# A change to a kernel

A Trainium2 kernel in raw Bass. Each change is traced through the code before it is run; then its result is given, and at the end why.

## The inputs

From the reference program:

~~~python
kernel_name = 'mk_prb_d1_jaxref_r8_8176f8'
_drawn_inputs = setup_inputs
def setup_inputs(seed: int=0):
    np.random.seed(seed)
    _w = jnp.asarray
    def _L0_attn_setup():
        import jax, jax.numpy as jnp
        import numpy as np
        B, S, D, H, DH = (4, 256, 128, 16, 64)
        SCALE = 1.0 / DH ** 0.5
        LN_EPS = 1e-05
        def _layer_norm(x, gamma, beta):
            mu = jnp.mean(x, axis=-1, keepdims=True)
            var = jnp.mean(jnp.square(x - mu), axis=-1, keepdims=True)
            return gamma * (x - mu) * jax.lax.rsqrt(var + LN_EPS) + beta
        key = jax.random.key(seed)
        ks = jax.random.split(key, 5)
        h = jax.random.normal(ks[0], (B, S, D), dtype=jnp.float32)
        Wq = SCALE * jax.random.normal(ks[1], (D, H * DH), dtype=jnp.float32)
        Wk = SCALE * jax.random.normal(ks[2], (D, H * DH), dtype=jnp.float32)
        Wv = SCALE * jax.random.normal(ks[3], (D, H * DH), dtype=jnp.float32)
        Wo = SCALE * jax.random.normal(ks[4], (H * DH, D), dtype=jnp.float32)
        gamma = jnp.ones((D,), dtype=jnp.float32)
        beta = jnp.zeros((D,), dtype=jnp.float32)
        return {'h': h, 'Wq': Wq, 'Wk': Wk, 'Wv': Wv, 'Wo': Wo, 'gamma': gamma, 'beta': beta}
    _L0_attn_in = _L0_attn_setup()
    def _L0_ffn_setup():
        import jax, jax.numpy as jnp
        import numpy as np
        D_MODEL, D_FF, N_EXPERTS, TOP_K = (128, 256, 8, 2)
        B, S = (2, 256)
        key = jax.random.key(seed)
        ks = jax.random.split(key, 6)
        sd = 1.0 / np.sqrt(D_MODEL)
        sf = 1.0 / np.sqrt(D_FF)
        return {'x': jax.random.normal(ks[0], (B, S, D_MODEL), jnp.float32), 'router_w': jax.random.normal(ks[1], (N_EXPERTS, D_MODEL), jnp.float32) * sd, 'gate_w': jax.random.normal(ks[2], (N_EXPERTS, D_MODEL, D_FF), jnp.float32) * sd, 'gate_b': jnp.zeros((N_EXPERTS, D_FF), jnp.float32), 'up_w': jax.random.normal(ks[3], (N_EXPERTS, D_MODEL, D_FF), jnp.float32) * sd, 'up_b': jnp.zeros((N_EXPERTS, D_FF), jnp.float32), 'down_w': jax.random.normal(ks[4], (N_EXPERTS, D_FF, D_MODEL), jnp.float32) * sf, 'down_b': jnp.zeros((N_EXPERTS, D_MODEL), jnp.float32)}
    _L0_ffn_in = _L0_ffn_setup()
    _d = {'L0_attn_h': _L0_attn_in['h'], 'L0_attn_Wq': _L0_attn_in['Wq'], 'L0_attn_Wk': _L0_attn_in['Wk'], 'L0_attn_Wv': _L0_attn_in['Wv'], 'L0_attn_Wo': _L0_attn_in['Wo'], 'L0_attn_gamma': _L0_attn_in['gamma'], 'L0_attn_beta': _L0_attn_in['beta'], 'L0_ffn_router_w': _L0_ffn_in['router_w'], 'L0_ffn_gate_w': _L0_ffn_in['gate_w'], 'L0_ffn_gate_b': _L0_ffn_in['gate_b'], 'L0_ffn_up_w': _L0_ffn_in['up_w'], 'L0_ffn_up_b': _L0_ffn_in['up_b'], 'L0_ffn_down_w': _L0_ffn_in['down_w'], 'L0_ffn_down_b': _L0_ffn_in['down_b']}
    _x0 = _d['L0_attn_h']
    _d['L0_attn_h'] = jax.random.normal(jax.random.fold_in(jax.random.key(seed), 1), (4, 512, 128), dtype=_x0.dtype)
    del _x0
    return _d
def setup_inputs(seed=0):
    import zlib
    import numpy as np
    out = dict(_drawn_inputs(seed))
    spreads = {'L0_attn_gamma': (1.0, 0.2),
     'L0_attn_beta': (0.0, 0.1),
     'L0_ffn_gate_b': (0.0, 0.339),
     'L0_ffn_up_b': (0.0, 0.336),
     'L0_ffn_down_b': (0.0, 0.1)}
    factors = {}
    for name, (base, spread) in spreads.items():
        noise = np.random.default_rng([zlib.crc32(name.encode()), seed]).standard_normal(out[name].shape)
        drawn = base * np.exp(spread * noise) if base else spread * noise
        out[name] = jnp.asarray(drawn.astype(out[name].dtype))
    for name, factor in factors.items():
        out[name] = (out[name] * factor).astype(out[name].dtype)
    return out
~~~

## The kernel

This version passes the check below. Parts that the changes do not touch are left out, as marked.

~~~python
from contextlib import ExitStack
import concourse.bass as bass
from concourse import mybir
ALU = mybir.AluOpType
ACT = mybir.ActivationFunctionType
AX = mybir.AxisListType
F32 = mybir.dt.float32
F32R = mybir.dt.float32r
I32 = mybir.dt.int32
U32 = mybir.dt.uint32
P = 128
B, S, D = 4, 512, 128
T = B * S
NT = T // P
TB = S // P
DH = 64
NP = 8
E = 8
F = 256
NF = F // P
TILES = 39
GROUPS = 10
# ... lines 23 to 35 stand in the diff
        def sem(name):
            return ctx.enter_context(nc.semaphore(name))
        ident = sb("ident", [P, P])
        ones = sb("ones", [P, P])
        ones_r = sb("ones_r", [P, P], F32R)
        pick = sb("pick", [P, TB])
        rest = sb("rest", [P, NT, D])
        xn = sb("xn", [P, NT, ROW])
        acc = sb("acc", [P, 3 * TB, D])
        gb = sb("gb", [P, 2, D])
        prob = sb("prob", [P, NT, E])
# ... lines 47 to 65 left out
        own = sb("own", [P, 2, E])
        sel = sb("sel", [P, 2, 4 * GROUPS])
        sel_r = sb("sel_r", [P, 4 * GROUPS], F32R)
        table = sb("table", [1, 4 * GROUPS], I32)
        pos = sb("pos", [P, 2, NT], U32)
        slot_cols = sb("slot_cols", [P, 2, NT, 2])
        wcol = sb("wcol", [P, 4 * GROUPS])
        home = sb("home", [P, 4 * GROUPS], U32)
# ... lines 74 to 81 stand in the diff
        v_now = sb("v_now", [P, TB, NP * P])
        k_hi = sb("k_hi", [P, 2, S], F32R)
        k_lo = sb("k_lo", [P, 2, S], F32R)
        q_hi = sb("q_hi", [P, 2, S], F32R)
        q_lo = sb("q_lo", [P, 2, S], F32R)
        shift = sb("shift", [P, 2, S], F32R)
        q_top = sb("q_top", [P, 2, P])
        psums = sb("psums", [P, 3, 2, S])
# ... lines 90 to 101 left out
        wqk_hi = nc.alloc_sbuf_tensor_at("wqk_hi", [P, 2, NP * P], F32R, offset=top - 4 * 16384)
        wqk_lo = nc.alloc_sbuf_tensor_at("wqk_lo", [P, 2, NP * P], F32R, offset=top - 4 * 16384 + 8192)
        xt_hi = nc.alloc_sbuf_tensor_at("xt_hi", [P, T], F32R, offset=top - 16384)
        xt_lo = nc.alloc_sbuf_tensor_at("xt_lo", [P, T], F32R, offset=top - 8192)
# ... lines 106 to 108 left out
        y_in = nc.alloc_sbuf_tensor_at("y_in", [P, 2, NT, D], F32, offset=top - 2 * 16384)
# ... lines 110 to 119 left out
        wqk = raw[:, 0:2 * NP * P].rearrange("p (a n) -> p a n", a=2)
        wv_in = raw[:, 2 * NP * P:3 * NP * P]
        zeros = psums[:, 2, :, :].rearrange("p h s -> p (h s)")[:, 0:4 * ROW].rearrange("p (k f) -> p k f", k=4)
        psum = ctx.enter_context(nc.psum_tensor("psum", [P, 8, 512], F32))
        sc_bank = 0
        k_bank, q_bank, v_bank, share_bank, o_bank, den_bank = 0, 1, 2, 3, 6, 7
        turned = psum[:, 4, 0:P]
        turn_bank = 5
# ... lines 128 to 134 stand in the diff
        const_made = sem("const_made")
        pick_made = sem("pick_made")
        wv_rounded = sem("wv_rounded")
        wv_split = sem("wv_split")
        wqk_rounded = sem("wqk_rounded")
        w_split = sem("w_split")
        w_split_all = sem("w_split_all")
        stat_step = sem("stat_step")
        var_ready = sem("var_ready")
        var_log = sem("var_log")
        root_ready = sem("root_ready")
        root_step = sem("root_step")
        scale_ready = sem("scale_ready")
        xn_ready = sem("xn_ready")
        xt_turned = sem("xt_turned")
        xt_hi_ready = sem("xt_hi_ready")
        xt_lo_ready = sem("xt_lo_ready")
# ... lines 152 to 157 stand in the diff
        route_step = sem("route_step")
        shifted = sem("shifted")
        marked = sem("marked")
        picked = sem("picked")
        exp_ready = sem("exp_ready")
        den_kept = sem("den_kept")
        weight_ready = sem("weight_ready")
        slots_ready = sem("slots_ready")
        counted = sem("counted")
        counts_kept = sem("counts_kept")
        table_ready = sem("table_ready")
        table_summed = sem("table_summed")
        table_kept = sem("table_kept")
        placed = sem("placed")
        weight_put = sem("weight_put")
# ... lines 173 to 178 stand in the diff
        bias_rounded = sem("bias_rounded")
        bias_split = sem("bias_split")
        qk_ready = sem("qk_ready")
        hi_ready = sem("hi_ready")
        lo_ready = sem("lo_ready")
        top_scores = sem("top_scores")
        top_ready = sem("top_ready")
        top_turned = sem("top_turned")
# ... lines 187 to 217 left out
        beta_added = sem("beta_added")
# ... lines 219 to 223 left out
        out_ready = sem("out_ready")
        stored = sem("stored")
        UNITS = NP * B
        LAST = UNITS - 1
        FIRST = [(t, 0) for t in range(TB)]
        def slices(u):
# ... lines 230 to 233 left out
            b, j = (u - 1) // NP, (u - 1) % NP
            if j < TB:
                return [(TB * b + j, 1, v_bank)] if b else []
            return [(TB * (b + 1) + j - TB, 0, v_bank)] if b + 1 < B else []
        def slices_before(u):
            return len(FIRST) + sum(len(slices(i)) for i in range(u))
        def bank_of_share(u):
            return share_bank if u + 4 < UNITS else k_bank
# ... lines 242 to 245 left out
        def att(b):
            tiles = slice(TB * b, TB * b + TB)
            return acc[:, tiles, :] if b < B - 1 else xn[:, tiles, 0:D]
        def att_tile(t):
            return acc[:, t, :] if t < (B - 1) * TB else xn[:, t, 0:D]
        def scatter_plan():
            order = [(b, slot, t) for b, slot in ((3, 0), (2, 0), (3, 1), (0, 0), (2, 1), (1, 0), (0, 1), (1, 1))
# ... lines 253 to 257 left out
        def _(pe):
            def turn(b, bank):
                for k in range(TB):
                    pe.wait_ge(xn_ready, TB * b + k + 1)
                    mm = pe.transpose(psum[:, bank, P * k:P * k + P], xn[:, TB * b + k, 0:D], ident[:, :])
                mm.then_inc(xt_turned, 1)
            def turn_rows():
                pe.wait_ge(rows_loaded, 48)
                pe.transpose(psum[:, share_bank, 64:64 + E], rows[:, :], ident[0:E, 0:E])
                for a in range(2):
                    mm = pe.matmul(psum[:, share_bank, 128 + D * a:128 + D * a + D], ones[0:1, :], grow[:, a, :],
                                   start=True, stop=True)
                mm.then_inc(rows_turned, 1)
            def project_v(t, half, bank):
                cols, tok = slice(512 * half, 512 * half + 512), slice(P * t, P * t + P)
                o = psum[:, bank, :]
                pe.matmul(o, xt_hi[:, tok], wv_hi[:, cols], start=True, stop=False)
                pe.matmul(o, xt_hi[:, tok], wv_lo[:, cols], start=False, stop=False)
                pe.matmul(o, xt_lo[:, tok], wv_hi[:, cols], start=False, stop=True).then_inc(v_ready, 1)
# ... lines 277 to 287 stand in the diff
                tok, cols = slice(S * b, S * b + S), slice(P * pair, P * pair + P)
                if pair == 0:
                    pe.wait_ge(*((xt_lo_ready, b + 1) if u else (xt_hi_ready, 1)))
                if u == 0:
                    pe.wait_ge(w_split, 2)
                if u == 2:
                    pe.wait_ge(w_split_all, 1)
                for which, bank in ((1, k_bank), (0, q_bank)):
                    o = psum[:, bank + 2 if u == 1 else bank, :]
                    pe.matmul(o, wqk_hi[:, which, cols], xt_hi[:, tok], start=True, stop=False)
                    pe.matmul(o, wqk_lo[:, which, cols], xt_hi[:, tok], start=False, stop=False)
                    if u == 0 and which:
                        pe.wait_ge(xt_lo_ready, 1)
                    pe.matmul(o, wqk_hi[:, which, cols], xt_lo[:, tok], start=False, stop=True).then_inc(qk_ready, 1)
            def scores_for_max(u, qt):
# ... lines 303 to 307 left out
                for h in range(2):
                    of = slice(DH * h, DH * h + DH)
                    mm = pe.matmul(psum[:, mx_bank(qt) + h, :], q_hi[of, par, P * qt:P * qt + P], k_hi[of, par, :],
                                   start=True, stop=True)
                mm.then_inc(top_scores, 1)
# ... lines 313 to 315 left out
            def scores(u, kt):
                par, keys = u % 2, slice(P * kt, P * kt + P)
                for n, (of_k, of_q) in enumerate(((k_hi, q_hi), (k_lo, q_hi), (k_hi, q_lo))):
                    for h in range(2):
                        of = slice(DH * h, DH * h + DH)
                        pe.matmul(psum[:, sc_bank + 2 * (kt % 2) + h, :], of_k[of, par, keys], of_q[of, par, :],
                                  start=(n == 0), stop=False)
            def scores_shift(u, kt):
                for h in range(2):
                    of = slice(DH * h, DH * h + DH)
                    mm = pe.matmul(psum[:, sc_bank + 2 * (kt % 2) + h, :], ones_r[of, :], shift[of, u % 2, :],
                                   start=False, stop=True)
                mm.then_inc(scores_ready, 1)
            def values(u, kt):
                pair, par = u % NP, u % 2
                o = psum[:, last_o_bank if last(u) else o_bank, :]
                for h in range(2):
                    at = P * pair + DH * h
                    mm = pe.matmul(o[DH * h:DH * h + DH, :], v_now[:, kt, at:at + DH],
                                   probs[:, par, kt, h, :], start=(kt == 0), stop=(kt == TB - 1))
                if kt == TB - 1:
                    mm.then_inc(pv_done, 1)
            def denominators(u):
                pe.wait_ge(sums_ready, u + 1)
                o = psum[:, last_den_bank if last(u) else den_bank, :]
                for h in range(2):
                    mm = pe.matmul(o[DH * h:DH * h + DH, :], ones[:, 0:DH], psums[:, u % 2, h, :],
                                   start=True, stop=True)
                mm.then_inc(den_ready, 1)
            def output_share(u, bank):
                pe.wait_ge(o_ready, u + 1)
                for t in range(TB):
                    mm = pe.matmul(psum[:, bank, P * t:P * t + P], o_norm[:, P * t:P * t + P],
                                   wo_sb[:, u % NP, :], start=True, stop=True)
                mm.then_inc(wo_ready, 1)
            def last_shares():
                pe.wait_ge(o_ready, LAST)
                pe.wait_ge(added, LAST - 1)
                for t in range(TB):
                    pe.matmul(psum[:, t, 0:D], o_norm[:, P * t:P * t + P], wo_sb[:, (LAST - 1) % NP, :],
                              start=True, stop=False)
                for t in range(TB):
                    if t % 2 == 0:
                        pe.wait_ge(o_ready, LAST + 1 + t // 2)
                    pe.matmul(psum[:, t, 0:D], o_raw[:, 1, P * t:P * t + P], wo_sb[:, LAST % NP, :],
                              start=False, stop=True).then_inc(wo_ready, 1)
            def unit(u):
                more = u + 1 < UNITS
                for kt in range(TB):
# ... lines 365 to 370 left out
                    if kt == 1:
# ... lines 372 to 375 left out
                        if u == 1:
                            pe.wait_ge(rows_kept, 3)
# ... lines 378 to 387 left out
                    if more:
                        if kt == 0:
                            if 3 <= u <= 5:
                                pe.wait_ge(xt_lo_ready, u - 1)
                            if u == 2 or 6 <= u <= 8:
                                pe.wait_ge(logits_kept, u - 4 if u > 2 else 1)
# ... lines 394 to 410 left out
                for n, (t, half, bank) in enumerate(slices(u)):
# ... lines 412 to 414 left out
                    project_v(t, half, bank)
# ... lines 416 to 424 left out
                if u == 1:
                    pe.wait_ge(rows_kept, 3)
                    route_logits(0, turn_bank)
                if 2 <= u <= 4:
                    turn(u - 1, turn_bank)
                if 5 <= u <= 7:
                    route_logits(u - 4, turn_bank)
# ... lines 432 to 441 left out
            def count_slots():
                pe.wait_ge(slots_ready, 1)
                chosen = routed[:, 3, :, :].rearrange("p t e -> p (t e)")
                pe.matmul(psum[:, turn_bank, 0:P], upper_ones[:, :], chosen, start=True, stop=True)
                pe.matmul(psum[:, turn_bank, P:2 * P], ones[:, :], chosen, start=True, stop=True).then_inc(counted, 1)
            def sum_table():
                pe.wait_ge(table_ready, 1)
                pe.matmul(psum[0:1, turn_bank, 0:4 * GROUPS], whose_r[:, :], sel_r[:, :], start=True, stop=True)\
                  .then_inc(table_summed, 1)
            def turn_group(g):
# ... lines 452 to 454 left out
                for k in range(4):
                    mm = pe.transpose(psum[:, in_bank, P * k:P * k + P], xs_in[:, g % 2, k, 0:D], ident[:, :])
                mm.then_inc(xs_turned, 1)
            def gate_up(i, e):
                g, o = i // 4, psum[:, gate_bank + i % 2, :]
                tok = slice(P * (i % 4), P * (i % 4) + P)
# ... lines 461 to 467 left out
                pe.matmul(o, xst_hi[:, g % 2, tok], of_hi, start=True, stop=False)
                pe.matmul(o, xst_hi[:, g % 2, tok], of_lo, start=False, stop=False)
                pe.matmul(o, xst_lo[:, g % 2, tok], of_hi, start=False, stop=False)
# ... lines 471 to 478 left out
            def turn_hidden(i):
# ... lines 480 to 482 left out
                for c in range(NF):
                    mm = pe.transpose(psum[:, hid_bank, P * c:P * c + P], hid[:, P * c:P * c + P], ident[:, :])
                mm.then_inc(hid_turned, 1)
            def down(i, e):
                pe.wait_ge(hid_kept, i + 1)
                for c in range(NF):
                    mm = pe.matmul(psum[:, y_bank + i % 4, 0:D], hid_t[:, i % 2, P * c:P * c + P],
                                   wd[c][:, bass.ds(e, 1), :].rearrange("p n d -> p (n d)"),
                                   start=False, stop=(c == NF - 1))
                mm.then_inc(down_ready, 1)
# ... lines 493 to 514 left out
            keep_warm(WARM)
            turn(0, turn_bank)
            keep_warm(FILL)
# ... lines 518 to 541 left out
        def _(act):
            def inverse_root(b):
                g = slice(TB * b, TB * b + TB)
# ... lines 545 to 548 left out
            def norm(b):
                act.wait_ge(scale_ready, b)
                for t in range(TB * b, TB * b + TB):
                    act.activation(xn[:, t, 0:D], rest[:, t, :], ACT.Identity, bias=small[:, 3, t:t + 1],
                                   scale=small[:, 2, t:t + 1]).then_inc(xn_ready, 1)
            def base_inverse_root(b):
                g = slice(TB * b, TB * b + TB)
                act.wait_ge(base_var, b + 1)
                act.activation(small[:, 5, g], small[:, 4, g], ACT.Ln).then_inc(base_log, 1)
                act.wait_ge(base_log, b + 1)
                act.activation(small[:, 6, g], small[:, 5, g], ACT.Exp, scale=-0.5).then_inc(base_root, 1)
            def round_w(e):
                act.wait_ge(w_loaded[e % 2], 32 * (e // 2) + 32)
# ... lines 562 to 571 stand in the diff
                act.wait_ge(xt_turned, b + 1)
                act.activation(xt_hi[:, S * b:S * b + S], psum[:, bank, :], ACT.Copy).then_inc(xt_hi_ready, 1)
            def keep_v(n, t, half, bank):
# ... lines 575 to 584 stand in the diff
                act.activation(k_hi[:, par, :], psum[:, k_bank + first, :], ACT.Copy).then_inc(hi_ready, 1)
                act.wait_ge(qk_ready, 2 * u + 2)
                act.activation(q_hi[:, par, :], psum[:, q_bank + first, :], ACT.Copy).then_inc(hi_ready, 1)
            def copy_output(u):
                act.wait_ge(pv_done, u + 1)
                act.activation(o_raw[:, u % 2, :], psum[:, o_bank, :], ACT.Copy).then_inc(o_copied, 1)
            def guess_inverse(u):
                act.wait_ge(den_ready, u + 1)
                if last(u):
# ... lines 594 to 597 left out
            def exponent(u, kt):
                act.wait_ge(scores_ready, 4 * u + kt + 1)
                bank = sc_bank + 2 * (kt % 2)
                act.activation(probs[:, u % 2, kt, :, :], psum[:, bank:bank + 2, :], ACT.Exp, scale=SCALE)\
                   .then_inc(probs_ready, 1)
            def unit(u):
# ... lines 604 to 609 left out
                for kt in range(TB):
                    exponent(u, kt)
                if u + 2 < UNITS:
                    upper(u + 2)
                for n, (t, half, bank) in enumerate(slices(u)):
                    if n:
                        keep_rows()
                    keep_v(slices_before(u) + n, t, half, bank)
# ... lines 618 to 623 stand in the diff
                    act.wait_ge(bias_split, 1)
                if u >= 1:
                    guess_inverse(u - 1)
                if u == HOST - 1:
                    round_group(0)
# ... lines 629 to 638 stand in the diff
                    inverse_root(u)
# ... lines 640 to 647 stand in the diff
                       .then_inc(counts_kept, 1)
                    act.activation(scan[:, 0, 8:, :].rearrange("p t e -> p (t e)"), psum[:, turn_bank, P:2 * P], ACT.Copy)\
                       .then_inc(counts_kept, 1)
                if u == 18:
                    act.wait_ge(table_summed, 1)
                    act.activation(table[:, :], psum[0:1, turn_bank, 0:4 * GROUPS], ACT.Copy).then_inc(table_kept, 1)
            def silu(i):
                act.wait_ge(gate_ready, i + 1)
# ... lines 656 to 658 left out
            def keep_hidden(i):
# ... lines 660 to 662 left out
                act.activation(hid_t[:, i % 2, :], psum[:, hid_bank, 0:2 * P], ACT.Copy).then_inc(hid_kept, 1)
            def round_group(g):
                act.wait_ge(xs_turned, g + 1)
                if g >= 2:
                    act.wait_ge(gate_ready, 4 * g - 4)
                act.activation(xst_hi[:, g % 2, :], psum[:, in_bank, :], ACT.Copy).then_inc(xst_hi_ready, 1)
            def experts():
                for i in range(TILES + 1):
                    if i < TILES:
                        silu(i)
                    if i % 4 == 1 and i // 4 + 1 < GROUPS:
                        round_group(i // 4 + 1)
# ... lines 675 to 689 stand in the diff
                unit(u)
            copy_output(LAST - 1)
            guess_inverse(LAST)
            base_inverse_root(B - 1)
        @block.vector
        def _(dve):
            step = 0
            def variances(b):
                nonlocal step
                dve.wait_ge(x_loaded[b], 16)
                for t in range(TB * b, TB * b + TB):
                    dve.bn_stats(stats[:, t, :], rest[:, t, :]).then_inc(stat_step, 1)
# ... lines 702 to 707 left out
                g = slice(TB * b, TB * b + TB)
                dve.tensor_scalar(small[:, 0, g], mv[:, g, 1], EPS, None, ALU.add).then_inc(var_ready, 1)
            def roots(b):
                nonlocal step
                dve.wait_ge(root_ready, b + 1)
                g = slice(TB * b, TB * b + TB)
# ... lines 714 to 722 left out
            def norm(b):
                for t in range(TB * b, TB * b + TB):
                    dve.scalar_tensor_tensor(out=xn[:, t, 0:D], in0=rest[:, t, :], scalar=mv[:, t, 0:1],
                                             in1=small[:, 2, t:t + 1].to_broadcast([P, D]),
                                             op0=ALU.subtract, op1=ALU.mult).then_inc(xn_ready, 1)
            def lower_xt(b, bank):
                dve.wait_ge(xt_hi_ready, b + 1)
                dve.tensor_tensor(xt_lo[:, S * b:S * b + S], psum[:, bank, :],
# ... lines 731 to 738 stand in the diff
                dve.wait_ge(hi_ready, 2 * u + 2 - which)
                dve.tensor_tensor(lo[:, par, :], psum[:, bank, :], hi[:, par, :].bitcast(F32), ALU.subtract)\
                   .then_inc(lo_ready, 1)
            def maximum(u, qt):
                dve.wait_ge(top_scores, 4 * u + qt + 1)
                tops = q_top[:, u % 2, :].rearrange("p (h t) -> p h t", h=2)
                dve.tensor_reduce(tops[:, :, qt], psum[:, mx_bank(qt):mx_bank(qt) + 2, :], AX.X, ALU.max)\
                   .then_inc(top_ready, 1)
# ... lines 747 to 757 left out
            def invert_more(u):
                dve.wait_ge(inv_ready, 2 * u + 1)
                dve.scalar_tensor_tensor(out=inv_den[:, :], in0=inv_den[:, :], scalar=2.0, in1=guess[:, :],
                                         op0=ALU.subtract, op1=ALU.mult).then_inc(inv_ready, 1)
            def unit(u):
                more = u + 1 < UNITS
                if u == HOST:
                    experts()
                if more:
# ... lines 767 to 773 stand in the diff
                    lower(u + 2, 0)
                if more:
                    set_shift(u + 1)
                if u == 0:
                    keep_router_rest()
                if u >= 2:
                    add_share(u - 2, bank_of_share(u - 2))
                if u >= 1:
                    invert(u - 1)
# ... lines 783 to 788 stand in the diff
                    keep_weights(0)
                    lower_group(0)
                if u in (10, 18, 26):
                    base_variances((u - 10) // 8)
                if u == 8:
                    dve.wait_ge(logits_kept, B)
                    dve.tensor_reduce(per_token[:, 0, :], prob[:, :, :], AX.X, ALU.max).then_inc(marked, 1)
                if 9 <= u <= 11:
# ... lines 797 to 802 left out
            def add_share(u, bank):
                b = u // NP
# ... lines 805 to 807 left out
                if u == NP * (B - 1):
                    for slot in range(2):
                        dve.wait_ge(scattered[b][slot], 16 * TB)
                so_far = att(b) if u % NP else xn[:, TB * b:TB * b + TB, 0:D]
                dve.tensor_tensor(att(b), so_far, psum[:, bank, :].rearrange("p (t d) -> p t d", t=TB),
                                  ALU.subtract).then_inc(added, 1)
            done = 0
            def base_variances(b):
                nonlocal done
                g = slice(TB * b, TB * b + TB)
                dve.wait_ge(added, NP * b + NP)
# ... lines 819 to 826 left out
            def base_roots(first, last):
                nonlocal done
                g = slice(TB * first, TB * last + TB)
# ... lines 830 to 839 left out
            def centre(t):
                dve.scalar_tensor_tensor(out=att_tile(t), in0=att_tile(t), scalar=mv[:, t, 0:1], in1=gb[:, 0, :],
                                         op0=ALU.subtract, op1=ALU.mult).then_inc(scaled, 1)
            def finish(t):
                dve.wait_ge(scaled, t + 1)
                dve.scalar_tensor_tensor(out=rest[:, t, :], in0=att_tile(t), scalar=small[:, 6, t:t + 1],
                                         in1=rest[:, t, :], op0=ALU.mult, op1=ALU.add).then_inc(out_ready, 1)
            def sum_y(b):
                dve.wait_ge(y_loaded[b], 32)
                dve.wait_ge(beta_added, B)
                part = rest[:, TB * b:TB * b + TB, :]
                for slot in range(2):
                    if slot:
                        dve.wait_ge(y_summed, 2 * (B - 1 - b) + 1)
                    elif b < B - 1:
                        dve.wait_ge(out_ready, TB * b + TB)
                    dve.tensor_tensor(part, part, y_in[:, slot, TB * b:TB * b + TB, :], ALU.add).then_inc(y_summed, 1)
            def last_norm():
# ... lines 858 to 860 left out
                for half in range(2):
                    cols = slice(256 * half, 256 * half + 256)
                    dve.tensor_tensor(o_raw[:, 1, cols], psum[:, last_o_bank, cols], inv_den[:, cols], ALU.mult)\
                       .then_inc(o_ready, 1)
            def last_rows():
                first, done_at = (B - 1) * TB, done
                g = slice(first, NT)
                def add(t):
                    dve.wait_ge(wo_ready, LAST + t)
                    dve.tensor_tensor(att_tile(first + t), att_tile(first + t), psum[:, t, 0:D], ALU.subtract)\
# ... lines 871 to 890 left out
                dve.wait_ge(base_root, B)
                half, root, product = (small[:, n, g] for n in (4, 6, 7))
                dve.scalar_tensor_tensor(out=product, in0=half, scalar=-0.5, in1=root, op0=ALU.mult, op1=ALU.mult)\
# ... lines 894 to 903 left out
            def lower_group(g):
                dve.wait_ge(xst_hi_ready, g + 1)
                dve.tensor_tensor(xst_lo[:, g % 2, :], psum[:, in_bank, :], xst_hi[:, g % 2, :].bitcast(F32),
                                  ALU.subtract).then_inc(xst_lo_ready, 1)
# ... lines 908 to 925 left out
            def experts():
                base_roots(0, 2)
                for i in range(TILES + 2):
# ... lines 929 to 933 left out
                    if i >= 2:
                        keep_y(i - 2)
                    if 5 <= i < 17:
                        centre(i - 5)
                    if i == 17:
                        dve.wait_ge(beta_added, B)
                    if 17 <= i < 29:
                        finish(i - 17)
# ... lines 942 to 952 stand in the diff
            dve.wait_ge(pick_made, 2)
            for t in range(TB):
                maximum(0, t)
            lower(1, 1)
            set_shift(0)
            lower(1, 0)
            for u in range(UNITS):
                unit(u)
# ... lines 961 to 965 left out
        def _(pool):
# ... lines 967 to 989 left out
            def norm_scales(b):
                g = slice(TB * b, TB * b + TB)
# ... lines 992 to 1004 left out
            def split(e):
                pool.wait_ge(w_rounded, e + 1)
                pool.tensor_tensor(w_lo[:, e, :], stage[:, e % 2, :], w_hi[:, e, :].bitcast(F32), ALU.subtract)\
# ... lines 1008 to 1021 left out
            logit, power, slot0, slot1 = prob[:, :, :], routed[:, 2, :, :], routed[:, 0, :, :], routed[:, 1, :, :]
# ... lines 1023 to 1025 left out
            def mark_first():
                pool.wait_ge(marked, 1)
                pool.tensor_tensor(routed[:, 0, :, :], logit, spread(best), ALU.subtract).then_inc(shifted, 1)
# ... lines 1029 to 1031 left out
            def first_slot():
                pool.wait_ge(marked, 2)
                pool.wait_ge(exp_ready, 1)
                ordered(pool.tensor_tensor(slot0, chosen, spread(mark), ALU.subtract))
# ... lines 1036 to 1038 left out
            def mark_second():
                pool.wait_ge(marked, 3)
                ordered(pool.tensor_tensor(chosen, chosen, spread(second), ALU.subtract))
                ordered(pool.tensor_scalar(chosen, chosen, 0.0, None, ALU.is_equal))
                pool.tensor_tensor(chosen, chosen, first_of, ALU.mult).then_inc(picked, 1)
            def second_slot():
                pool.wait_ge(marked, 4)
                ordered(pool.tensor_tensor(slot1, chosen, spread(mark), ALU.subtract))
# ... lines 1047 to 1051 left out
            def count_up():
# ... lines 1053 to 1058 left out
                ordered(pool.tensor_tensor(filled[:, :, :], scan[:, 0, NT + 7, :].unsqueeze(2).to_broadcast([P, E, NT]),
                                           steps128[:, :].unsqueeze(1).to_broadcast([P, E, NT]), ALU.subtract))
# ... lines 1061 to 1082 left out
            def tell_tiles():
# ... lines 1084 to 1089 left out
                pool.tensor_tensor(sel_r[:, :], sel[:, 0, :], sel[:, 1, :], ALU.subtract).then_inc(table_ready, 1)
            def set_weights(b):
                g = slice(TB * b, TB * b + TB)
                pool.wait_ge(scattered[b][0], 16 * TB)
                pool.tensor_scalar(xn[:, g, D:], slot_cols[:, 1, g, :], 0.0, None, ALU.add).then_inc(weight_put, 1)
            def scatter(b, slot, t):
                if slot == 0 and t == 3 * TB:
                    pool.wait_ge(placed, 1)
                    pool.wait_ge(zeroed, 16 * GROUPS)
                if slot == 1 and t % TB == 0:
                    set_weights(b)
                    pool.wait_ge(weight_put, (3, 4, 2, 1)[b])
                pool.indirect_dma_start(out=xs[:, :], out_offset=bass.IndirectOffsetOnAxis(ap=pos[:, slot, t:t + 1], axis=0),
                                        in_=xn[:, t, :], in_offset=None).then_inc(scattered[b][slot], 16)
# ... lines 1104 to 1110 left out
            def extra(u):
# ... lines 1112 to 1128 left out
                if 17 <= u <= HOST - 2:
                    for b, slot, t in scatter_plan()[u - 17]:
                        scatter(b, slot, t)
            def add_beta():
                pool.wait_ge(xn_ready, NT)
                for b in range(B):
                    part = rest[:, TB * b:TB * b + TB, :]
                    pool.tensor_tensor(part, part, gb[:, 1, :].unsqueeze(1).to_broadcast([P, TB, D]), ALU.add)\
                        .then_inc(beta_added, 1)
# ... lines 1138 to 1145 left out
            pool.wait_ge(zeros_made, 1)
            pool.memset(zeros[:, :, D + 1], float(4 * T)).then_inc(zeros_made, 1)
            pool.wait_ge(const_made, 5)
            pool.tensor_tensor(pick[:, :], ident[:, 0:TB], ident[:, DH:DH + TB], ALU.add).then_inc(pick_made, 1)
            pool.wait_ge(pick_made, 1)
            pool.tensor_scalar(pick[:, :], pick[:, :], -1.0, None, ALU.mult).then_inc(pick_made, 1)
            def split_wv(half):
                cols = slice(512 * half, 512 * half + 512)
# ... lines 1154 to 1162 stand in the diff
            pool.tensor_tensor(wqk_lo[:, :, 2 * P:], wqk[:, :, 2 * P:], wqk_hi[:, :, 2 * P:].bitcast(F32), ALU.subtract)\
                .then_inc(w_split_all, 1)
            pool.memset(upper_ones[:, :], 1.0).then_inc(const_made, 1)
            pool.memset(bias_r[:, :].bitcast(F32), 0.0).then_inc(const_made, 1)
            pool.memset(is_lo[:, :], -1.0).then_inc(const_made, 1)
            pool.wait_ge(const_made, 8)
            pool.affine_select(out=upper_ones[:, :], in_=upper_ones[:, :], compare_op=ALU.is_gt, fill=0.0,
                               base=0, pattern=[[1, P]], channel_multiplier=-1).then_inc(const_made, 1)
# ... lines 1171 to 1178 left out
            for slot in range(2):
                pool.iota(slot_cols[:, slot, :, 1], [[P, NT]], base=T * slot, channel_multiplier=1,
# ... lines 1181 to 1197 left out
            for u in range(UNITS):
# ... lines 1199 to 1203 left out
                        send_y(i)
                if 2 <= u <= 4:
                    norm_scales(u - 1)
                first_sums(u)
                if u == 0:
                    pool.wait_ge(zeroed, 16 * GROUPS)
                other_sums(u)
                if u == 0:
# ... lines 1212 to 1217 stand in the diff
                sp.dma_start(stage[:, e % 2, 0:F], gate_w[e, :, :]).then_inc(w_loaded[e % 2], 16)
                sp.dma_start(stage[:, e % 2, F:2 * F], up_w[e, :, :]).then_inc(w_loaded[e % 2], 16)
            def load_group(g):
                if g >= 2:
                    sp.wait_ge(xs_turned, g - 1)
                    sp.wait_ge(wcol_kept, g - 1)
                sp.dma_start(xs_in[:, g % 2, :, :], xs[4 * P * g:4 * P * g + 4 * P, :].rearrange("(k p) f -> p k f", p=P))\
                  .then_inc(xs_loaded[g % 2], 16)
            def load_y(b):
# ... lines 1227 to 1241 stand in the diff
                sp.dma_start(bias_in[row:row + E, F:2 * F], up_b).then_inc(bias_loaded, 16)
                sp.dma_start(bias_in[row:row + E, 2 * F:], down_b).then_inc(bias_loaded, 16)
            load_expert(0)
            load_expert(1)
            sp.wait_ge(zeros_made, 2)
            for g in range(GROUPS):
                sp.dma_start(xs[4 * P * g:4 * P * g + 4 * P, :].rearrange("(k p) f -> p k f", p=P), zeros)\
                  .then_inc(zeroed, 16)
            for e in range(2, E):
                sp.wait_ge(w_parted, e - 1)
                load_expert(e)
            sp.wait_ge(qk_ready, 4 * NP)
            for c in range(NF):
                sp.dma_start(wd[c][:, :, :], down_w[:, P * c:P * c + P, :].rearrange("e p d -> p e d")).then_inc(wd_loaded, 16)
            sp.wait_ge(qk_ready, 2 * UNITS)
            for b in range(B):
                for slot in range(2):
                    sp.wait_ge(scattered[b][slot], 16 * TB)
            for g in range(GROUPS):
                load_group(g)
            for n in range(4):
                sp.wait_ge(y_sent[n], 16 * len(range(n, TILES, 4)))
            sp.wait_ge(gate_ready, TILES)
            for b in (3, 2, 1, 0):
                load_y(b)
# ... lines 1267 to 1277 stand in the diff
        'L0_ffn_down_b']
_OUTS = [((4, 512, 128), 'float32')]
def kernel(**inputs):
    import numpy as _np
    import concourse.bacc as _bacc
    from concourse import mybir as _mybir
    from concourse.bass_utils import run_bass_kernel_spmd as _run
    nc = _bacc.Bacc("TRN2", target_bir_lowering=False, num_devices=1)
# ... lines 1286 to 1297 left out
~~~

## The check

Each version is built for the chip and then run in the instruction-level simulator with its race detector on. The run must end, and the outputs must be finite and agree with the reference within bounds. A version can fail by a data race, a semaphore race, a deadlock, NaN or inf, wrong values, a read of memory that it has not written, or a refusal by the build. The simulator fills memory that was never written with NaN and refuses most reads of bytes that still belong to an earlier tile.

## Change 1, to the kernel above

~~~diff
--- before.py
+++ after.py
@@ -23,13 +23,13 @@
 ROW = D + 2
 HOST = 30
 EPS = 1e-5
-WARM = 22
-FILL = 5
+WARM = 15
+FILL = 4
 SCALE = DH ** -0.5
 def layer_kernel(nc: bass.Bass, x, wq, wk, wv, wo, gamma, beta, router_w,
                  gate_w, gate_b, up_w, up_b, down_w, down_b, out):
-    xr = x.rearrange("b (t p) d -> p (b t) d", p=P)
-    outr = out.rearrange("b (t p) d -> p (b t) d", p=P)
+    xr = x.rearrange("b (p t) d -> p b t d", p=P)
+    outr = out.rearrange("b (p t) d -> p b t d", p=P)
     with ExitStack() as ctx:
         def sb(name, shape, dt=F32):
             return ctx.enter_context(nc.sbuf_tensor(name, shape, dt))
@@ -74,8 +74,7 @@
         small = sb("small", [P, 8, NT])
         stats = sb("stats", [P, NT, 6])
         mv = sb("mv", [P, NT, 2])
-        rw_hi = sb("rw_hi", [P, E], F32R)
-        rw_lo = sb("rw_lo", [P, E], F32R)
+        rw_parts = sb("rw_parts", [P, 2, E], F32R)
         wv_hi = sb("wv_hi", [P, NP * P], F32R)
         wv_lo = sb("wv_lo", [P, NP * P], F32R)
         wo_sb = sb("wo_sb", [P, NP, D])
@@ -128,7 +127,7 @@
         last_o_bank, last_den_bank = 5, 4
         gate_bank, in_bank, hid_bank, y_bank = 0, 2, 3, 4
         x_loaded = [sem(f"x_loaded{b}") for b in range(B)]
-        wv_loaded = sem("wv_loaded")
+        wv_loaded = [sem(f"wv_loaded{half}") for half in range(2)]
         rows_loaded = sem("rows_loaded")
         wqk_loaded = sem("wqk_loaded")
         wo_loaded = sem("wo_loaded")
@@ -152,6 +151,7 @@
         rows_turned = sem("rows_turned")
         rows_kept = sem("rows_kept")
         logits_ready = sem("logits_ready")
+        logits_begun = sem("logits_begun")
         logits_kept = sem("logits_kept")
         v_ready = sem("v_ready")
         v_kept = sem("v_kept")
@@ -173,6 +173,7 @@
         scattered = [[sem(f"scattered{b}_{slot}") for slot in range(2)] for b in range(B)]
         y_loaded = [sem(f"y_loaded{b}") for b in range(B)]
         y_summed = sem("y_summed")
+        first_summed = sem("first_summed")
         zeroed = sem("zeroed")
         zeros_made = sem("zeros_made")
         bias_loaded = sem("bias_loaded")
@@ -277,11 +278,10 @@
             def route_logits(b, bank):
                 pe.wait_ge(xt_lo_ready, b + 1)
                 for t in range(TB * b, TB * b + TB):
-                    at = E * (t % TB)
-                    o, tok = psum[:, bank, at:at + E], slice(P * t, P * t + P)
-                    pe.matmul(o, xt_hi[:, tok], rw_hi[:, :], start=True, stop=False)
-                    pe.matmul(o, xt_hi[:, tok], rw_lo[:, :], start=False, stop=False)
-                    mm = pe.matmul(o, xt_lo[:, tok], rw_hi[:, :], start=False, stop=True)
+                    at, tok = 2 * E * (t % TB), slice(P * t, P * t + P)
+                    both = rw_parts[:, :, :].rearrange("p a e -> p (a e)")
+                    pe.matmul(psum[:, bank, at:at + 2 * E], xt_hi[:, tok], both, start=True, stop=False)
+                    mm = pe.matmul(psum[:, bank, at:at + E], xt_lo[:, tok], rw_parts[:, 0, :], start=False, stop=True)
                 mm.then_inc(logits_ready, 1)
             def project(u):
                 b, pair = u // NP, u % NP
@@ -562,10 +562,11 @@
                 act.activation(w_hi[:, e, :], stage[:, e % 2, :], ACT.Copy).then_inc(w_rounded, 1)
             def round_wv(half):
                 cols = slice(512 * half, 512 * half + 512)
+                act.wait_ge(wv_loaded[half], 16)
                 act.activation(wv_hi[:, cols], wv_in[:, cols], ACT.Copy).then_inc(wv_rounded, 1)
             def keep_rows():
                 act.wait_ge(rows_turned, 1)
-                act.activation(rw_hi[:, :], psum[:, share_bank, 64:64 + E], ACT.Copy).then_inc(rows_kept, 1)
+                act.activation(rw_parts[:, 0, :], psum[:, share_bank, 64:64 + E], ACT.Copy).then_inc(rows_kept, 1)
                 act.activation(gb[:, :, :].rearrange("p a n -> p (a n)"), psum[:, share_bank, 128:128 + 2 * D], ACT.Copy)\
                    .then_inc(rows_kept, 1)
             def copy_xt(b, bank):
@@ -575,10 +576,6 @@
                 act.wait_ge(v_ready, n + 1)
                 act.activation(v_now[:, t % TB, 512 * half:512 * half + 512], psum[:, bank, :], ACT.Copy)\
                    .then_inc(v_kept, 1)
-            def keep_logits(b, bank):
-                act.wait_ge(logits_ready, b + 1)
-                act.activation(prob[:, TB * b:TB * b + TB, :].rearrange("p t e -> p (t e)"),
-                               psum[:, bank, 0:TB * E], ACT.Copy).then_inc(logits_kept, 1)
             def upper(u):
                 par, first = u % 2, 2 if u == 1 else 0
                 act.wait_ge(qk_ready, 2 * u + 1)
@@ -618,6 +615,8 @@
                 if u == 0:
                     act.wait_ge(bias_loaded, 96)
                     act.activation(bias_part[:, :], bias_in[:, :], ACT.Copy).then_inc(bias_rounded, 1)
+                if u in (11, 19, 27):
+                    base_inverse_root((u - 11) // 8)
                 if 2 <= u <= 4:
                     norm(u - 1)
                 if u == 1:
@@ -629,10 +628,6 @@
                     act.preload_act_table_set("silu_and_others")
                 if 2 <= u <= 4:
                     copy_xt(u - 1, turn_bank)
-                if u == 1:
-                    keep_logits(0, turn_bank)
-                if 5 <= u <= 7:
-                    keep_logits(u - 4, turn_bank)
                 if u < E:
                     round_w(u)
                 if 1 <= u <= 3:
@@ -640,8 +635,6 @@
                 if u == 9:
                     act.wait_ge(shifted, 1)
                     act.activation(routed[:, 2, :, :], routed[:, 0, :, :], ACT.Exp).then_inc(exp_ready, 1)
-                if u in (10, 18, 26):
-                    base_inverse_root((u - 10) // 8)
                 if u == 13:
                     act.wait_ge(counted, 1)
                     act.activation(rank[:, :, :].rearrange("p t e -> p (t e)"), psum[:, turn_bank, 0:P], ACT.Copy)\
@@ -675,15 +668,13 @@
                     if i >= 1:
                         keep_hidden(i - 1)
                 act.preload_act_table_set("natural_log_exp_and_others")
-            act.dma_start(wv_in, wv).then_inc(wv_loaded, 16)
             act.preload_act_table_set("natural_log_exp_and_others")
             inverse_root(0)
-            act.wait_ge(wv_loaded, 16)
             round_wv(0)
-            round_wv(1)
             copy_xt(0, turn_bank)
             upper(0)
             upper(1)
+            round_wv(1)
             for n, (t, half) in enumerate(FIRST):
                 keep_v(n, t, half, n % 2)
             for u in range(UNITS):
@@ -731,8 +722,15 @@
                                   xt_hi[:, S * b:S * b + S].bitcast(F32), ALU.subtract).then_inc(xt_lo_ready, 1)
             def keep_router_rest():
                 dve.wait_ge(rows_kept, 2)
-                dve.tensor_tensor(rw_lo[:, :], psum[:, share_bank, 64:64 + E], rw_hi[:, :].bitcast(F32), ALU.subtract)\
+                dve.tensor_tensor(rw_parts[:, 1, :], psum[:, share_bank, 64:64 + E], rw_parts[:, 0, :].bitcast(F32), ALU.subtract)\
                    .then_inc(rows_kept, 1)
+            def keep_logits(b, bank):
+                dve.wait_ge(logits_ready, b + 1)
+                parts = psum[:, bank, 0:TB * 2 * E].rearrange("p (t a e) -> p t a e", t=TB, a=2)
+                dve.tensor_copy(prob[:, TB * b:TB * b + TB, :], parts[:, :, 0, :]).then_inc(logits_begun, 1)
+                dve.wait_ge(logits_begun, b + 1)
+                dve.tensor_tensor(prob[:, TB * b:TB * b + TB, :], prob[:, TB * b:TB * b + TB, :], parts[:, :, 1, :], ALU.add)\
+                   .then_inc(logits_kept, 1)
             def lower(u, which):
                 par, bank = u % 2, (k_bank if which else q_bank) + (2 if u == 1 else 0)
                 hi, lo = (k_hi, k_lo) if which else (q_hi, q_lo)
@@ -767,7 +765,7 @@
                     for qt in range(TB):
                         maximum(u + 1, qt)
                 if last(u):
-                    for b in (3, 2, 1, 0):
+                    for b in (3, 2, 1):
                         sum_y(b)
                 if u + 2 < UNITS:
                     lower(u + 2, 1)
@@ -783,6 +781,10 @@
                     invert_more(u - 1)
                 if 2 <= u <= 4:
                     lower_xt(u - 1, turn_bank)
+                if u == 1:
+                    keep_logits(0, turn_bank)
+                if 5 <= u <= 7:
+                    keep_logits(u - 4, turn_bank)
                 if 1 <= u <= 3:
                     variances(u)
                 if u == HOST - 1:
@@ -942,11 +944,6 @@
             variances(0)
             roots(0)
             norm(0)
-            dve.wait_ge(wqk_loaded, 32)
-            dve.tensor_copy(wqk_hi[:, :, 0:2 * P], wqk[:, :, 0:2 * P]).then_inc(w_split, 1)
-            dve.wait_ge(w_split, 1)
-            dve.tensor_tensor(wqk_lo[:, :, 0:2 * P], wqk[:, :, 0:2 * P], wqk_hi[:, :, 0:2 * P].bitcast(F32),
-                              ALU.subtract).then_inc(w_split, 1)
             lower_xt(0, turn_bank)
             lower(0, 1)
             lower(0, 0)
@@ -1154,9 +1151,13 @@
                 pool.wait_ge(wv_rounded, half + 1)
                 pool.tensor_tensor(wv_lo[:, cols], wv_in[:, cols], wv_hi[:, cols].bitcast(F32), ALU.subtract)\
                     .then_inc(wv_split, 1)
-            pool.wait_ge(w_split, 2)
+            pool.wait_ge(wqk_loaded, 32)
+            pool.tensor_scalar(wqk_hi[:, :, 0:2 * P], wqk[:, :, 0:2 * P], 0.0, None, ALU.add).then_inc(w_split, 1)
+            pool.wait_ge(w_split, 1)
+            pool.tensor_tensor(wqk_lo[:, :, 0:2 * P], wqk[:, :, 0:2 * P], wqk_hi[:, :, 0:2 * P].bitcast(F32), ALU.subtract)\
+                .then_inc(w_split, 1)
             split_wv(0)
-            pool.wait_ge(wqk_loaded, 32)
+            pool.wait_ge(wqk_loaded, 64)
             pool.tensor_scalar(wqk_hi[:, :, 2 * P:], wqk[:, :, 2 * P:], 0.0, None, ALU.add).then_inc(wqk_rounded, 1)
             split_wv(1)
             pool.wait_ge(wqk_rounded, 1)
@@ -1212,6 +1213,14 @@
                     split_biases()
                 extra(u)
             normalise(LAST - 1)
+            pool.wait_ge(y_loaded[0], 32)
+            pool.wait_ge(beta_added, B)
+            pool.wait_ge(out_ready, TB)
+            for slot in range(2):
+                if slot:
+                    pool.wait_ge(first_summed, 1)
+                pool.tensor_tensor(rest[:, 0:TB, :], rest[:, 0:TB, :], y_in[:, slot, 0:TB, :], ALU.add)\
+                    .then_inc(first_summed, 1)
         @block.sync
         def _(sp):
             def load_expert(e):
@@ -1227,15 +1236,22 @@
                 for slot in range(2):
                     sp.dma_start(y_in[:, slot, TB * b:TB * b + TB, :], ysr[slot, :, TB * b:TB * b + TB, :])\
                       .then_inc(y_loaded[b], 16)
-            sp.dma_start(rest[:, 0:TB, :], xr[:, 0:TB, :]).then_inc(x_loaded[0], 16)
-            sp.dma_start(wqk[:, 0, :], wq).then_inc(wqk_loaded, 16)
-            sp.dma_start(wqk[:, 1, :], wk).then_inc(wqk_loaded, 16)
+            def load_x(b):
+                sp.dma_start(rest[:, TB * b:TB * b + TB, :], xr[:, b, :, :]).then_inc(x_loaded[b], 16)
+            def load_wqk(cols):
+                sp.dma_start(wqk[:, 0, cols], wq[:, cols]).then_inc(wqk_loaded, 16)
+                sp.dma_start(wqk[:, 1, cols], wk[:, cols]).then_inc(wqk_loaded, 16)
+            load_x(0)
+            load_wqk(slice(0, 2 * P))
+            for half in range(2):
+                cols = slice(512 * half, 512 * half + 512)
+                sp.dma_start(wv_in[:, cols], wv[:, cols]).then_inc(wv_loaded[half], 16)
+            load_wqk(slice(2 * P, NP * P))
             sp.dma_start(rows[:, :], router_w).then_inc(rows_loaded, 16)
             sp.dma_start(grow[:, 0, :], gamma.rearrange("(a n) -> a n", a=1)).then_inc(rows_loaded, 16)
             sp.dma_start(grow[:, 1, :], beta.rearrange("(a n) -> a n", a=1)).then_inc(rows_loaded, 16)
             for b in range(1, B):
-                sp.dma_start(rest[:, TB * b:TB * b + TB, :], xr[:, TB * b:TB * b + TB, :])\
-                  .then_inc(x_loaded[b], 16)
+                load_x(b)
             sp.dma_start(wo_sb[:, :, :], wo.rearrange("(n f) d -> f n d", f=P)).then_inc(wo_loaded, 16)
             for row in (0, E):
                 sp.dma_start(bias_in[row:row + E, 0:F], gate_b).then_inc(bias_loaded, 16)
@@ -1267,11 +1283,13 @@
             for b in (2, 1, 0, 3):
                 n = TB if b < B - 1 else TB // 2
                 for t in range(TB * b, TB * b + TB, n):
-                    if b < B - 1:
+                    if b == 0:
+                        sp.wait_ge(first_summed, 2)
+                    elif b < B - 1:
                         sp.wait_ge(y_summed, 2 * (B - b))
                     else:
                         sp.wait_ge(out_ready, t + n)
-                    sp.dma_start(outr[:, t:t + n, :], rest[:, t:t + n, :]).then_inc(stored, 16)
+                    sp.dma_start(outr[:, b, t - TB * b:t - TB * b + n, :], rest[:, t:t + n, :]).then_inc(stored, 16)
             sp.wait_ge(stored, 16 * (B + 1))
 _INS = ['L0_attn_h', 'L0_attn_Wq', 'L0_attn_Wk', 'L0_attn_Wv', 'L0_attn_Wo', 'L0_attn_gamma', 'L0_attn_beta',
         'L0_ffn_router_w', 'L0_ffn_gate_w', 'L0_ffn_gate_b', 'L0_ffn_up_w', 'L0_ffn_up_b', 'L0_ffn_down_w',
~~~

### Trace

1. The diff, hunk by hunk.
- `WARM`, `FILL`: fewer warming matmuls. `xr`, `outr`: tokens become `(p t)`, shape [P, B, TB, D].
- `rw_hi`, `rw_lo` become `rw_parts` [P, 2, E].
- `wv_loaded` becomes two semaphores; `logits_begun` and `first_summed` are new.
- `route_logits`: 16 columns per tile, two matmuls.
- `round_wv` gains a wait; `keep_rows` writes `rw_parts[:, 0, :]`.
- `keep_logits` moves from ACT to DVE and adds two PSUM halves.
- `base_inverse_root` moves from units 10, 18, 26 to 11, 19, 27.
- ACT prologue: the `wv` DMA goes to SP; `round_wv(1)` moves after `upper(1)`.
- DVE: `sum_y` loses b = 0; the first split of `wqk` leaves DVE.
- Pool: takes that split with `wqk_loaded` 32, then 64 for the rest; sums batch 0 at the end.
- SP: `load_x`, `load_wqk` in two column ranges, `wv` by halves; batch 0's store waits on `first_summed`.

2. Layout. `x.rearrange("b (p t) d -> p b t d", p=P)` puts token 4p+t of batch b at partition p, tile 4b+t. The store uses `outr[:, b, t - TB * b:...]`, which for b = 3 and n = 2 takes t = 12 and 14, giving inner ranges 0:2 and 2:4. Input and output use the same map. It permutes tokens within a batch, while attention sums over all keys of that batch and routing is per token. The values stay right.

3. Router. For b = 0, t = 0..3, `at` = 0, 16, 32, 48. The first matmul writes 16 columns with start=True; the second adds 8 columns at `at`. Does a later tile's start spoil an earlier tile? The Trainium skill's PSUM page says a start clears the bits of the bank, not data. Each tile's group is closed before the next starts, so its data survives. Columns 0..7 hold hi·hi + lo·hi, columns 8..15 hi·lo: the same three products as before.

4. Who writes `rw_parts`? ACT writes part 0 (`rows_kept`), DVE waits 2 and writes part 1, making 3. PE issues `pe.wait_ge(rows_kept, 3)` before `route_logits(0, turn_bank)`. Both halves exist by then.

5. `keep_logits` on DVE: the copy raises `logits_begun`, DVE waits b+1, then the add reads `prob` and one PSUM operand. One PSUM tensor input is legal. Bank 5 is reused by PE only after `logits_kept`: in unit 2 at 1, in units 6..8 at u-4 = 2..4. For b = 1 at u = 5, kept becomes 2 and unit 6 waits 2. At u = 8 DVE waits B = 4, which its own unit 7 completed. Could u = 1 lock up? `lower(3, ...)` precedes `keep_logits(0, ...)`, and PE's wait on `rows_kept` 3 was met by DVE in unit 0; no printed line makes PE's `route_logits(0)` wait on a later DVE step of unit 1.

6. ACT `base_inverse_root((u - 11) // 8)` at 11, 19, 27 gives b = 0, 1, 2, after DVE's `base_variances` at 10, 18, 26. The producer is still one unit earlier, and base_roots(0, 2) is in unit 30.

7. Prologue cycle check. Pool: `wqk` columns 0:256, then `split_wv(0)` needing `wv_rounded` 1, then the remainder's `wqk_hi`, then `split_wv(1)` needing 2, then the remainder's `wqk_lo`. ACT raises 1 before `copy_xt(0)`, and 2 after `upper(1)`, which needs `qk_ready` through project(1). Projections 0 and 1 use columns 0:128 and 128:256 and need only `w_split` 2. `FIRST` uses half 0. No circle appears in the printed lines; PE's prologue order is partly left out.

8. `wv` by halves: `wv_loaded[half]` receives one DMA of 16, and `round_wv(half)` waits 16 on that semaphore. Each wait has one increment that can meet it.

9. `wqk` load. SP runs `load_wqk(slice(0, 2 * P))`: two DMAs, each `.then_inc(wqk_loaded, 16)`. Two `wv` DMAs follow, then `load_wqk(slice(2 * P, NP * P))`: two more DMAs, each `.then_inc(wqk_loaded, 16)`. The total is 64. Between them SP issues no wait. Pool does `pool.wait_ge(wqk_loaded, 32)` and reads `wqk[:, :, 0:2 * P]`. Must 32 mean the first pair? The four DMAs may all be in flight when the value passes 32. The skill's DMA page says completion on an issuing engine is not FIFO, and that when two DMAs in flight share a semaphore, a wait for the earlier one may pass on increments from the later one; it asks for one semaphore per in-flight slot. For instance, `wq` early, part of `wk` early and part of late `wq` make 32 while early `wk` has not fully landed. Nothing orders the late increments after the wait: Pool's 32 is not something SP waits for.

10. Could another line separate the pairs? Between the two calls SP has only the `wv` DMAs, which carry no wait. Before the change `wqk_loaded` reached exactly 32 with both waits at the full total, so the ambiguity is new. Other shared counts printed here avoid it: `rows_loaded` 48, `bias_loaded` 96 and `zeroed` 160 are waited at full totals, and `w_loaded[e % 2]` is refilled after `w_parted`. The suspicion stands: the 32 wait can be met by different increments. Its consequence would be a read of unlanded `wqk` bytes, but the semaphore itself is ambiguous on every schedule.

11. Pool's first split itself: write `wqk_hi`, raise `w_split`, wait 1, subtract, raise to 2. Both increments come from Pool, and the read after write is covered. The rest of the columns waits 64, the full total, which is sound.

12. Tail. DVE `sum_y` for b = 3, 2, 1 waits `y_summed` 1, 3, 5 between slots; SP's stores wait 4 for b = 2 and 6 for b = 1. Pool waits `y_loaded[0]` 32, `beta_added` 4, `out_ready` 4. `finish(0..3)` supplies the first four `out_ready` increments in DVE order. Pool waits `first_summed` 1 between its two adds over `rest[:, 0:TB, :]`, and SP waits 2. All operands are SBUF, so Pool can access them. This region is ordered.

13. Weighing. Router, output sum, layout and `wv` halves close on their own lines. The one open place is `pool.wait_ge(wqk_loaded, 32)` against four unordered DMA increments on one semaphore. It lies near the start of the run, before any result is formed. The forecast is a semaphore race there; the unordered read behind it would be the secondary description.

Verdict before the run: it fails with a semaphore race (chance of passing: 10 in 100).

### Result

The version failed with a semaphore race.

~~~text
SemaphoreRace: Pool (I-6609) waits for semaphore $107 wqk_loaded >= 32, which can be met by SP (I-7460) (incremented it to 16), SP (I-7461) (incremented it to 32) and also by SP (I-7464) (incremented it to 48), SP (I-7465) (incremented it to 64): on hardware the wait may pass after either.
~~~

## Trying a fix

Steps 9 and 10 found this fault. Pool (I-6609) is the wait for `wqk_loaded` 32; SP (I-7460) and (I-7461) load the first columns, SP (I-7464) and (I-7465) the rest. The second pair needs its own semaphore, so that each wait is for a full total.

~~~diff
--- before.py
+++ after.py
@@ -131,4 +131,5 @@
         rows_loaded = sem("rows_loaded")
         wqk_loaded = sem("wqk_loaded")
+        wqk_rest_loaded = sem("wqk_rest_loaded")
         wo_loaded = sem("wo_loaded")
         const_made = sem("const_made")
@@ -1158,5 +1159,5 @@
                 .then_inc(w_split, 1)
             split_wv(0)
-            pool.wait_ge(wqk_loaded, 64)
+            pool.wait_ge(wqk_rest_loaded, 32)
             pool.tensor_scalar(wqk_hi[:, :, 2 * P:], wqk[:, :, 2 * P:], 0.0, None, ALU.add).then_inc(wqk_rounded, 1)
             split_wv(1)
@@ -1239,13 +1240,13 @@
             def load_x(b):
                 sp.dma_start(rest[:, TB * b:TB * b + TB, :], xr[:, b, :, :]).then_inc(x_loaded[b], 16)
-            def load_wqk(cols):
-                sp.dma_start(wqk[:, 0, cols], wq[:, cols]).then_inc(wqk_loaded, 16)
-                sp.dma_start(wqk[:, 1, cols], wk[:, cols]).then_inc(wqk_loaded, 16)
+            def load_wqk(cols, landed):
+                sp.dma_start(wqk[:, 0, cols], wq[:, cols]).then_inc(landed, 16)
+                sp.dma_start(wqk[:, 1, cols], wk[:, cols]).then_inc(landed, 16)
             load_x(0)
-            load_wqk(slice(0, 2 * P))
+            load_wqk(slice(0, 2 * P), wqk_loaded)
             for half in range(2):
                 cols = slice(512 * half, 512 * half + 512)
                 sp.dma_start(wv_in[:, cols], wv[:, cols]).then_inc(wv_loaded[half], 16)
-            load_wqk(slice(2 * P, NP * P))
+            load_wqk(slice(2 * P, NP * P), wqk_rest_loaded)
             sp.dma_start(rows[:, :], router_w).then_inc(rows_loaded, 16)
             sp.dma_start(grow[:, 0, :], gamma.rearrange("(a n) -> a n", a=1)).then_inc(rows_loaded, 16)
~~~

Each semaphore now receives two increments of 16 and its only printed wait is for 32, so both DMAs of the pair must have landed before Pool reads their columns. The loads stay split and free of new waits. One more semaphore is taken. The remaining risk is a second fault that the first one hid, such as an order that Pool formerly got from its wait on the DVE split, resting on left-out lines. A pass is likely. Chance of passing: 81 in 100.

The patched version passed the check.

The run confirms that the patched version passes in the simulator; it was not run on a chip. The patch cures the fault: it adds no wait and no order between the loads, and gives up nothing of the change except one more semaphore. The second fault that the forecast feared, resting on left-out lines, did not show. The printed lines show no other place to mend.

## Why change 1 failed

The rule is in the DMA page of the Trainium skill: completion is not FIFO per issuing engine, and two DMAs in flight on one semaphore let a wait pass early. Before the change `wqk_loaded` had two DMAs, and every printed wait stood at their full total.

A chip could be harmed: that page reports stale words read in this pattern on trn2. This kernel's own stale read was not run.

The trace in hindsight. Steps 9 and 10 decided it, and both hold. One detail is false: step 6 says that the producer is "still" one unit earlier, but before the change `base_inverse_root` stood at units 10, 18 and 26, the same units as `base_variances`; the gap of one unit is new. It does not bear on the failure.

The patched version keeps the router, layout, `wv` halves and tail edits, the shifted units of `base_inverse_root` and the first `wqk` split on Pool. Its pass supports, for the simulator, what steps 2 to 8 and 12 conclude, and what step 11 says of the first split. The wait for 64 that step 11 calls sound is replaced by the patch, so the pass says nothing of it. Step 7 rests partly on left-out PE lines, as it says; the pass shows that they formed no deadlock there.

To carry over. When one DMA load is split into stages on a shared semaphore, check whether a wait below the final total can be met by a later stage's increments. They are safe when they are ordered after the wait or after the increments that the wait counts, and they race when they are ordered after neither. Separate semaphores per stage are one cure, since they make each wait a full total.
